# A change to a kernel

A Trainium2 kernel in raw Bass. Each change is traced through the code before it is run; then its result is given, and at the end why.

## The inputs

From the reference program:

~~~python
kernel_name = 'mk_cond_resid_d1_seqx_r8_198ce9'
_drawn_inputs = setup_inputs
def setup_inputs(seed: int=0):
    np.random.seed(seed)
    _w = jnp.asarray
    def _rec_inputs():
        import jax
        import jax.numpy as jnp
        _rk = jax.random.key(seed)
        x = 7.22e-05 + 1 * jax.random.normal(jax.random.fold_in(_rk, 1), (32, 128, 128), jnp.float32)
        _lenS = 128 - jax.random.randint(jax.random.fold_in(_rk, 7), (32,), 0, max(1, 128 // 4) + 1, jnp.int32)
        _lenS2 = 128 - jax.random.randint(jax.random.fold_in(_rk, 8), (32,), 0, max(1, 128 // 4) + 1, jnp.int32)
        cond_8 = -0.104238 + 1.01173 * jax.random.normal(jax.random.fold_in(_rk, 11), (32, 8), jnp.float32)
        return (x, cond_8)
    x, cond_8 = _rec_inputs()
    def _L0_cond_setup():
        import jax, jax.numpy as jnp
        import numpy as np
        TOP_K = 2
        NUM_MOE_LAYERS = 12
        def _gemma_mlp(x, gate_w, up_w, down_w):
            g = jnp.einsum('bsh,hi->bsi', x, gate_w)
            u = jnp.einsum('bsh,hi->bsi', x, up_w)
            return jnp.einsum('bsi,ih->bsh', jax.nn.gelu(g, approximate=True) * u, down_w)
        key = jax.random.key(seed)
        ks = jax.random.split(key, 8)
        B, S, H, I, E = (32, 32, 128, 512, 8)
        std = 0.02
        return {'x': jax.random.normal(ks[0], (B, S, H), jnp.float32), 'router_logits': jax.random.normal(ks[1], (B, E), jnp.float32), 'skill_gate': jax.random.normal(ks[2], (E, H, I), jnp.float32) * std, 'skill_up': jax.random.normal(ks[3], (E, H, I), jnp.float32) * std, 'skill_down': jax.random.normal(ks[4], (E, I, H), jnp.float32) * std, 'shared_gate': jax.random.normal(ks[5], (H, I), jnp.float32) * std, 'shared_up': jax.random.normal(ks[6], (H, I), jnp.float32) * std, 'shared_down': jax.random.normal(ks[7], (I, H), jnp.float32) * std}
    _L0_cond_all = _L0_cond_setup()
    _L0_cond_in = {k: v for k, v in _L0_cond_all.items() if k in ('skill_gate', 'skill_up', 'skill_down', 'shared_gate', 'shared_up', 'shared_down')}
    del _L0_cond_all
    return {'x': x, 'cond_8': cond_8, 'L0_cond_skill_gate': _L0_cond_in['skill_gate'], 'L0_cond_skill_up': _L0_cond_in['skill_up'], 'L0_cond_skill_down': _L0_cond_in['skill_down'], 'L0_cond_shared_gate': _L0_cond_in['shared_gate'], 'L0_cond_shared_up': _L0_cond_in['shared_up'], 'L0_cond_shared_down': _L0_cond_in['shared_down']}
def setup_inputs(seed=0):
    import zlib
    import numpy as np
    out = dict(_drawn_inputs(seed))
    spreads = {}
    factors = {'cond_8': 7.115,
     'L0_cond_skill_gate': 6.409,
     'L0_cond_skill_up': 6.323,
     'L0_cond_skill_down': 6.326,
     'L0_cond_shared_gate': 4.734,
     'L0_cond_shared_up': 4.652,
     'L0_cond_shared_down': 4.649}
    for name, (base, spread) in spreads.items():
        noise = np.random.default_rng([zlib.crc32(name.encode()), seed]).standard_normal(out[name].shape)
        drawn = base * np.exp(spread * noise) if base else spread * noise
        out[name] = jnp.asarray(drawn.astype(out[name].dtype))
    for name, factor in factors.items():
        out[name] = (out[name] * factor).astype(out[name].dtype)
    return out
~~~

## The kernel

This version passes the check below. Lines that stand in the diff are not repeated here, as marked.

~~~python
from contextlib import ExitStack
import concourse.bass as bass
from concourse import mybir
ALU = mybir.AluOpType
ACT = mybir.ActivationFunctionType
AX = mybir.AxisListType
F32 = mybir.dt.float32
F16 = mybir.dt.float16
BF16 = mybir.dt.bfloat16
I32 = mybir.dt.int32
U32 = mybir.dt.uint32
RMAX = bass.bass_isa.ReduceOp.max
P = 128
TOP_K = 2
NUM_MOE_LAYERS = 12
EXP_SHIFT = 24
SCALE_FIELD = 204
# ... lines 18 to 24 stand in the diff
    W = shared.shape[1]
    I = W // 3
    C = I // P
    GR = 512 // S
    G = B // GR
    GN = GR * S
# ... lines 31 to 37 stand in the diff
            return ctx.enter_context(nc.sbuf_tensor(name, shape, dt))
        def ps(name, shape, dt=F32):
# ... lines 40 to 57 stand in the diff
        h_hi = sb("h_hi", [P, 4, GN], F16)
        h_lo = sb("h_lo", [P, 4, GN], F16)
        NS = 3 + G + 3
        XC, KC = 3, 3 + G
        n_part = sb("n_part", [P, NS], F32)
        n_all = sb("n_all", [P, NS], F32)
        e_half = sb("e_half", [P, NS], U32)
        s_bits = sb("s_bits", [P, NS], I32)
        i_bits = sb("i_bits", [P, NS], I32)
        sc = s_bits[:, :].bitcast(F32)
        inv = i_bits[:, :].bitcast(F32)
        prod = sb("prod", [P, 4], F32)
        T = G * C + B * TOP_K
        gate_sc = sb("gate_sc", [P, T], F32)
        factor = sb("factor", [P, T], F32)
        sh_inv = sb("sh_inv", [P, G], F32)
        sk_inv = sb("sk_inv", [P, B], F32)
        tmp_g = sb("tmp_g", [P, 2, G], F32)
        tmp_k = sb("tmp_k", [P, 2, G], F32)
        logits = sb("logits", [B, E], F32)
        neg_max = sb("neg_max", [B, 1], F32)
        expv = sb("expv", [B, E], F32)
        expsum = sb("expsum", [B, 1], F32)
        rsum = sb("rsum", [B, 1], F32)
        probs = sb("probs", [B, E], F32)
        top_v = sb("top_v", [B, 8], F32)
        top_i = sb("top_i", [B, 8], U32)
        pair = sb("pair", [B, 1], F32)
        rpair = sb("rpair", [B, 1], F32)
# ... lines 87 to 106 stand in the diff
        sh_in = sem("sh_in")
        sk_in = [sem(f"sk_in{n}") for n in range(SQ_GROUPS)]
        zeroed = sem("zeroed")
        consts = sem("consts")
        r_negmax = sem("r_negmax")
        r_exp = sem("r_exp")
        r_step = sem("r_step")
        r_spread = sem("r_spread")
# ... lines 115 to 121 stand in the diff
        s_step = sem("s_step")
        scaled = sem("scaled")
        tab_sh = sem("tab_sh")
        tab_sk = sem("tab_sk")
        t_step = sem("t_step")
        x_hi_ok = sem("x_hi_ok")
        x_lo_ok = sem("x_lo_ok")
        sh_hi_ok = sem("sh_hi_ok")
        sh_lo_ok = sem("sh_lo_ok")
        sk_hi_ok = sem("sk_hi_ok")
        sk_lo_ok = sem("sk_lo_ok")
        gu_ready = sem("gu_ready")
        gelu_ready = sem("gelu_ready")
# ... lines 135 to 156 stand in the diff
            nc.gpsimd.memset(ones_col[:, :], 1.0).then_inc(consts, 1)
            nc.gpsimd.memset(ones32[:, :], 1.0).then_inc(consts, 1)
# ... lines 159 to 192 stand in the diff
            act.wait_ge(cond_in, 16)
# ... lines 194 to 238 stand in the diff
            nc.vector.tensor_reduce(neg_max[:, :], logits[:, :], AX.X, ALU.max, negate=True).then_inc(r_negmax, 1)
            dve.wait_ge(r_exp, 1)
            nc.vector.reciprocal(rsum[:, :], expsum[:, :]).then_inc(r_step, 1)
            dve.wait_ge(r_step, 1)
            nc.vector.tensor_scalar(probs[:, :], expv[:, :], rsum[:, 0:1], None, ALU.mult).then_inc(r_step, 1)
            dve.wait_ge(r_step, 2)
            nc.vector.max(top_v[:, :], probs[:, :]).then_inc(r_step, 1)
            dve.wait_ge(r_step, 3)
            nc.vector.max_index(top_i[:, :], top_v[:, :], probs[:, :]).then_inc(r_step, 1)
            nc.vector.tensor_tensor(pair[:, :], top_v[:, 0:1], top_v[:, 1:2], ALU.add).then_inc(r_step, 1)
            dve.wait_ge(r_step, 5)
            nc.vector.tensor_copy(route[:, TOP_K:], top_i[:, 0:TOP_K]).then_inc(r_step, 1)
            nc.vector.reciprocal(rpair[:, :], pair[:, :]).then_inc(r_step, 1)
            dve.wait_ge(r_step, 7)
            nc.vector.tensor_scalar(w_raw[:, :], top_v[:, 0:TOP_K], rpair[:, 0:1], None, ALU.mult).then_inc(r_step, 1)
            dve.wait_ge(r_step, 8)
            nc.vector.tensor_scalar(w_live[:, :], w_raw[:, :], 1.0 / NUM_MOE_LAYERS, None, ALU.mult).then_inc(r_step, 1)
            dve.wait_ge(r_step, 9)
            nc.vector.scalar_tensor_tensor(out=route[:, 0:TOP_K], in0=w_raw[:, :], scalar=1.0 - 1.0 / NUM_MOE_LAYERS,
                                           in1=w_live[:, :], op0=ALU.mult, op1=ALU.add).then_inc(r_step, 1)
# ... lines 259 to 265 stand in the diff
                                        ALU.logical_shift_right).then_inc(s_step, 1)
                dve.wait_ge(s_step, batch + 1)
                nc.vector.tensor_scalar(i_bits[:, a:b], e_half[:, a:b], ONE_EXP, INV_FIELD * ONE_EXP,
                                        ALU.mult, ALU.add)
                nc.vector.tensor_scalar(s_bits[:, a:b], e_half[:, a:b], -ONE_EXP, SCALE_FIELD * ONE_EXP,
                                        ALU.mult, ALU.add).then_inc(scaled, 1)
# ... lines 272 to 278 stand in the diff
                ix, sx = inv[:, XC + a:XC + b], sc[:, XC + a:XC + b]
                n_g = b - a
                nc.vector.tensor_scalar(gate_sc[:, a * C:b * C].rearrange("p (j c) -> p j c", c=C),
                                        ix.unsqueeze(2).broadcast_to([P, n_g, C]), inv[:, 0:1], None, ALU.mult).then_inc(t_step, 1)
                nc.vector.tensor_scalar(factor[:, a * C:b * C].rearrange("p (j c) -> p j c", c=C),
                                        sx.unsqueeze(2).broadcast_to([P, n_g, C]), HIDDEN_SHIFT, sc[:, 0:1],
                                        ALU.mult, ALU.mult).then_inc(t_step, 1)
                nc.vector.tensor_scalar(tmp_g[:, 0, a:b], ix, inv[:, 1:2], 1.0 / HIDDEN_SHIFT,
                                        ALU.mult, ALU.mult).then_inc(t_step, 1)
                dve.wait_ge(t_step, 4 * n + 3)
# ... lines 289 to 316 stand in the diff
            nc.vector.tensor_reduce(n_part[:, XC:XC + 1], norm_w[:, NRM_X0:NRM_SH], AX.X, ALU.max).then_inc(n_max, 1)
            dve.wait_ge(norms, 2)
            nc.vector.tensor_reduce(n_part[:, XC + 1:KC], norm_x.rearrange("p (j r) -> p j r", r=GR), AX.X,
                                    ALU.max).then_inc(n_max, 1)
            scales(0, 0, XC + 1)
# ... lines 322 to 329 stand in the diff
            shared_tables(1, 1, G)
# ... lines 331 to 361 stand in the diff
                                            ALU.mult, ALU.mult).then_inc(t_step, 1)
                    nc.vector.tensor_scalar(tmp_k[:, 1, :], sx, HIDDEN_SHIFT, sc[:, KC:KC + 1], ALU.mult, ALU.mult).then_inc(t_step, 1)
                    per_g = GR * TOP_K
                    sk_gsc = gate_sc[:, SH_STEPS:].rearrange("p (j m) -> p j m", m=per_g)
                    nc.vector.tensor_scalar(sk_gsc, ix.unsqueeze(2).broadcast_to([P, G, per_g]), inv[:, KC:KC + 1], None,
                                            ALU.mult).then_inc(t_step, 1)
                    dve.wait_ge(t_step, 11)
                    nc.vector.tensor_tensor(factor[:, SH_STEPS:].rearrange("p (j m) -> p j m", m=per_g),
                                            tmp_k[:, 1, :].unsqueeze(2).broadcast_to([P, G, per_g]),
                                            wexp[:, :, :].rearrange("p (j r) k -> p j (r k)", r=GR), ALU.mult)
                    nc.vector.scalar_tensor_tensor(out=sk_inv[:, :].rearrange("p (j r) -> p j r", r=GR),
                                                   in0=tmp_k[:, 0, :].unsqueeze(2).broadcast_to([P, G, GR]),
# ... lines 374 to 492 stand in the diff
    import concourse.bacc as bacc
    from concourse.bass_utils import run_bass_kernel_spmd
    x, cond = np.asarray(x), np.ascontiguousarray(cond_8)
    sg, su, sd = np.asarray(L0_cond_skill_gate), np.asarray(L0_cond_skill_up), np.asarray(L0_cond_skill_down)
    hg, hu, hd = np.asarray(L0_cond_shared_gate), np.asarray(L0_cond_shared_up), np.asarray(L0_cond_shared_down)
    B, S, H = x.shape
    E, _, I = sg.shape
    C = I // 128
    xT = np.ascontiguousarray(x.transpose(2, 0, 1).reshape(H, B * S))
    skills = np.ascontiguousarray(np.concatenate(
# ... lines 503 to 512 stand in the diff
~~~

## The check

Each version is built for the chip and then run in the instruction-level simulator with its race detector on. The run must end, and the outputs must be finite and agree with the reference within bounds. A version can fail by a data race, a semaphore race, a deadlock, NaN or inf, wrong values, a read of memory that it has not written, or a refusal by the build. The simulator fills memory that was never written with NaN and refuses most reads of bytes that still belong to an earlier tile. The race detector takes semaphore waits and drains, with what follows from them, as order. Queue order serves between TensorE's matmuls and transposes, except in the row-tile case below; on another engine it does not order a compute instruction's write after an earlier compute instruction's read, whatever the distance. It also counts as data races, when nothing orders them, two engines on one PSUM bank and 32-partition quadrant, reads included; two matmuls from different row tiles of one tiling mode into one bank and quadrant; and two Pool instructions in which different Q7 cores both read or both write the same 16 partitions, the cores being counted from each operand's start partition. A wait on an engine's compute instruction covers its earlier compute instructions. Most reads of SBUF or PSUM bytes last written under another tensor's name are refused, padding included.

## Change 1, to the kernel above

~~~diff
--- before.py
+++ after.py
@@ -18,7 +18,7 @@
 INV_FIELD = 254 - SCALE_FIELD
 ONE_EXP = float(2 ** 23)
 HIDDEN_SHIFT = float(2.0 ** -45)
-def build(nc, xT, cond, skills, shared, outT):
+def build(nc, xT, xS, cond, skills, shared, outS):
     B, E = cond.shape
     H = xT.shape[0]
     S = xT.shape[1] // B
@@ -31,7 +31,8 @@
     assert H == P and S == P and I == GN and C == 4 and G == 8 and E == 8
     SQ_GROUPS = 4
     EG = E // SQ_GROUPS
-    GATE, UP, DOWN = 0, I, 2 * I
+    W6 = 6
+    GATE, UP, DOWN = 0, 2, 4
     ctx = ExitStack()
     with ctx:
         def sb(name, shape, dt):
@@ -40,18 +41,16 @@
             return ctx.enter_context(nc.psum_tensor(name, shape, dt))
         def sem(name):
             return ctx.enter_context(nc.semaphore(name))
-        acc = sb("acc", [P, B * S], F32)
+        xT32 = sb("xT32", [P, B * S], F32)
+        acc = sb("acc", [P, B * H], F32)
         x_hi = sb("x_hi", [P, B * S], F16)
         x_lo = sb("x_lo", [P, B * S], F16)
         wsh32 = sb("wsh32", [P, W], F32)
-        wsh_hi = sb("wsh_hi", [P, W], F16)
-        wsh_lo = sb("wsh_lo", [P, W], F16)
+        wsh = sb("wsh", [P, W6, I], F16)
         wsk32 = sb("wsk32", [P, E * W], F32)
-        wsk_hi = sb("wsk_hi", [P, E * W], F16)
-        wsk_lo = sb("wsk_lo", [P, E * W], F16)
+        wsk = sb("wsk", [P, E * W6, I], F16)
         sq_x = sb("sq_x", [P, B * S], BF16)
-        sq_sh = sb("sq_sh", [P, W], BF16)
-        sq_sk = sb("sq_sk", [P, 2 * EG * W], BF16)
+        sq_w = sb("sq_w", [P, EG * W], BF16)
         ones_col = sb("ones_col", [P, 1], BF16)
         gel = sb("gel", [P, 2, GN], F32)
         h32 = sb("h32", [P, 3, GN], F32)
@@ -87,20 +86,21 @@
         w_raw = sb("w_raw", [B, TOP_K], F32)
         w_live = sb("w_live", [B, TOP_K], F32)
         route = sb("route", [B, 2 * TOP_K], F32)
-        ident = sb("ident", [B, B], F32)
+        ident = sb("ident", [P, P], F32)
         ones32 = sb("ones32", [B, P], F32)
         spread = sb("spread", [B, B, 2 * TOP_K], F32)
         wexp = sb("wexp", [P, B, TOP_K], F32)
         eoff = sb("eoff", [1, B * TOP_K], I32)
         g_ps = [ps(f"g_ps{k}", [P, GN]) for k in range(2)]
         u_ps = [ps(f"u_ps{k}", [P, GN]) for k in range(2)]
-        sh_out = ps("sh_out", [P, GN])
-        row_out = [ps(f"row_out{k}", [P, GN]) for k in range(2)]
-        norm_w = ps("norm_w", [P, 512])
+        out_ps = [ps(f"out_ps{k}", [P, 2, 2 * H]) for k in range(2)]
+        hT_ps = [ps(f"hT_ps{k}", [P, GN]) for k in range(2)]
         NRM_X0, NRM_SH, NRM_SK = 0, GR, GR + 3 * C
         NRM = NRM_SK + E * 3 * C
-        norm_x = row_out[0][:, 0:B - GR]
-        routed = row_out[1][:, 0:2 * TOP_K * B].rearrange("p (b q) -> p b q", b=B)
+        norm_w = hT_ps[0]
+        norm_x = hT_ps[1][:, 0:B - GR]
+        route_bc = hT_ps[1][:, B:B + 2 * TOP_K * B]
+        routed = route_bc.rearrange("p (b q) -> p b q", b=B)
         cond_in = sem("cond_in")
         x0_in = sem("x0_in")
         xr_in = sem("xr_in")
@@ -115,7 +115,6 @@
         r_routed = sem("r_routed")
         r_table = sem("r_table")
         sq_act = sem("sq_act")
-        sq_pool = sem("sq_pool")
         norms = sem("norms")
         n_max = sem("n_max")
         n_red = sem("n_red")
@@ -135,22 +134,32 @@
         h_ready = sem("h_ready")
         hi_ready = sem("hi_ready")
         lo_ready = sem("lo_ready")
-        down_done = sem("down_done")
+        hT_ready = sem("hT_ready")
+        skill_hi = sem("skill_hi")
+        skill_lo = sem("skill_lo")
+        bank_done = sem("bank_done")
+        row_done = sem("row_done")
+        xS_in = sem("xS_in")
         added = sem("added")
+        half_added = sem("half_added")
         stored = sem("stored")
         SH_STEPS = G * C
         block = ctx.enter_context(nc.Block())
         @block.sync
         def _(sp):
+            def load_skills(n):
+                sp.dma_start(wsk32[:, n * EG * W:(n + 1) * EG * W], skills[:, n * EG * W:(n + 1) * EG * W]).then_inc(sk_in[n], 16)
             sp.dma_start(logits[:, :], cond).then_inc(cond_in, 16)
-            sp.dma_start(acc[:, 0:GN], xT[:, 0:GN]).then_inc(x0_in, 16)
+            sp.dma_start(xT32[:, 0:GN], xT[:, 0:GN]).then_inc(x0_in, 16)
             sp.dma_start(wsh32[:, :], shared).then_inc(sh_in, 16)
-            sp.dma_start(acc[:, GN:], xT[:, GN:]).then_inc(xr_in, 16)
-            for n in range(SQ_GROUPS):
-                sp.dma_start(wsk32[:, n * EG * W:(n + 1) * EG * W], skills[:, n * EG * W:(n + 1) * EG * W]).then_inc(sk_in[n], 16)
+            sp.dma_start(xT32[:, GN:], xT[:, GN:]).then_inc(xr_in, 16)
+            load_skills(0)
+            sp.dma_start(acc[:, :], xS).then_inc(xS_in, 16)
+            for n in range(1, SQ_GROUPS):
+                load_skills(n)
             with sp.Fori(0, G) as j:
-                sp.wait_ge(added, GR * j + (G + GR))
-                sp.dma_start(outT[:, bass.ds(j * GN, GN)], acc[:, bass.ds(j * GN, GN)]).then_inc(stored, 16)
+                sp.wait_ge(added, GR * j + (2 * G + GR))
+                sp.dma_start(outS[:, bass.ds(j * GN, GN)], acc[:, bass.ds(j * GN, GN)]).then_inc(stored, 16)
             sp.wait_ge(stored, 16 * G)
         @block.gpsimd
         def _(pool):
@@ -159,34 +168,19 @@
             nc.gpsimd.memset(ident[:, :], 0.0).then_inc(zeroed, 1)
             pool.wait_ge(zeroed, 1)
             nc.gpsimd.affine_select(out=ident[:, :], in_=ident[:, :], compare_op=ALU.not_equal, fill=1.0, base=0,
-                                    pattern=[[-1, B]], channel_multiplier=1).then_inc(consts, 1)
+                                    pattern=[[-1, P]], channel_multiplier=1).then_inc(consts, 1)
             def reduce_norms(batch, a, b):
                 pool.wait_ge(n_max, batch + 1)
                 nc.gpsimd.partition_all_reduce(n_all[:, a:b], n_part[:, a:b], P, RMAX).then_inc(n_red, 1)
-            def square(n):
-                pool.wait_ge(sk_in[n], 16)
-                if n >= 2:
-                    pool.wait_ge(norms, 2 + n - 1)
-                w = wsk32[:, n * EG * W:(n + 1) * EG * W]
-                o = (n % 2) * EG * W
-                nc.gpsimd.tensor_tensor(sq_sk[:, o:o + EG * W], w, w, ALU.mult).then_inc(sq_pool, 1)
             def low_part(t, k3, k4):
                 pool.wait_ge(hi_ready, t + 1)
                 nc.gpsimd.tensor_tensor(h_lo[:, k4, :], h32[:, k3, :], h_hi[:, k4, :], ALU.subtract).then_inc(lo_ready, 1)
             reduce_norms(0, 0, XC + 1)
             reduce_norms(1, XC + 1, KC)
-            square(0)
             for t in range(SH_STEPS):
                 low_part(t, t % 3, t % 4)
-                if t % C == C - 1 and 0 < t // C < SQ_GROUPS:
-                    square(t // C)
                 if t == C * SQ_GROUPS:
                     reduce_norms(2, KC, NS)
-            with pool.Fori(0, (B * TOP_K - 4) // 12) as i:
-                for s in range(12):
-                    low_part(SH_STEPS + 12 * i + s, (SH_STEPS + s) % 3, s % 4)
-            for t in range(B * TOP_K - 4, B * TOP_K):
-                low_part(SH_STEPS + t, (SH_STEPS + t) % 3, t % 4)
         @block.scalar
         def _(act):
             act.wait_ge(r_negmax, 1)
@@ -194,45 +188,64 @@
             nc.scalar.activation(expv[:, :], logits[:, :], ACT.Exp, bias=neg_max[:, 0:1],
                                  accum_out=expsum[:, :]).then_inc(r_exp, 1)
             act.wait_ge(x0_in, 16)
-            nc.scalar.activation(sq_x[:, 0:GN], acc[:, 0:GN], ACT.Square).then_inc(sq_act, 1)
+            nc.scalar.activation(sq_x[:, 0:GN], xT32[:, 0:GN], ACT.Square).then_inc(sq_act, 1)
             act.wait_ge(sh_in, 16)
-            nc.scalar.activation(sq_sh[:, :], wsh32[:, :], ACT.Square).then_inc(sq_act, 1)
+            nc.scalar.activation(sq_w[:, 0:W], wsh32[:, :], ACT.Square).then_inc(sq_act, 1)
             act.wait_ge(xr_in, 16)
-            nc.scalar.activation(sq_x[:, GN:], acc[:, GN:], ACT.Square).then_inc(sq_act, 1)
+            nc.scalar.activation(sq_x[:, GN:], xT32[:, GN:], ACT.Square).then_inc(sq_act, 1)
             def x_high(j):
-                nc.scalar.activation(x_hi[:, bass.ds(j * GN, GN)], acc[:, bass.ds(j * GN, GN)], ACT.Copy,
+                nc.scalar.activation(x_hi[:, bass.ds(j * GN, GN)], xT32[:, bass.ds(j * GN, GN)], ACT.Copy,
                                      scale=sc[:, bass.ds(XC + j, 1)]).then_inc(x_hi_ok, 1)
             def gelu(t, k, table, n):
                 act.wait_ge(gu_ready, t + 1)
                 act.wait_ge(table, n)
                 nc.scalar.activation(gel[:, k, :], g_ps[k][:, :], ACT.Gelu_apprx_tanh,
                                      scale=gate_sc[:, bass.ds(t, 1)]).then_inc(gelu_ready, 1)
+            def square_skills(n):
+                act.wait_ge(sk_in[n], 16)
+                act.wait_ge(norms, 1 if n == 0 else 2 + n)
+                nc.scalar.activation(sq_w[:, :], wsk32[:, n * EG * W:(n + 1) * EG * W], ACT.Square).then_inc(sq_act, 1)
             act.wait_ge(scaled, 1)
             x_high(0)
             for q in range(3):
-                nc.scalar.activation(wsh_hi[:, q * I:(q + 1) * I], wsh32[:, q * I:(q + 1) * I], ACT.Copy,
+                nc.scalar.activation(wsh[:, 2 * q, :], wsh32[:, q * I:(q + 1) * I], ACT.Copy,
                                      scale=sc[:, q:q + 1]).then_inc(sh_hi_ok, 1)
-            act.wait_ge(scaled, 2)
             for c in range(C):
                 gelu(c, c % 2, tab_sh, 1)
+                if c == 0:
+                    act.wait_ge(scaled, 2)
                 x_high(1 + c)
-            with act.Fori(1, SQ_GROUPS) as j:
+            square_skills(0)
+            for j in range(1, SQ_GROUPS):
                 for c in range(C):
                     gelu(j * C + c, c % 2, tab_sh, 2)
-                x_high(j + C)
+                    if c == 1:
+                        x_high(j + C)
+                square_skills(j)
             with act.Fori(SQ_GROUPS, G) as j:
+                w = wsk32[:, :].rearrange("p (e w) -> p e w", e=E)[:, bass.ds((j - SQ_GROUPS) * EG, EG), :]
+                split = wsk[:, :, :].rearrange("p (e m) i -> p e m i", e=E)[:, bass.ds((j - SQ_GROUPS) * EG, EG), :, :]
                 for c in range(C):
                     gelu(j * C + c, c % 2, tab_sh, 2)
                     if c < 3:
                         act.wait_ge(scaled, 3)
-                        o = (j - SQ_GROUPS) * (EG * W)
-                        hi = wsk_hi[:, bass.ds(o, EG * W)].rearrange("p (e w) -> p e w", e=EG)
-                        w = wsk32[:, bass.ds(o, EG * W)].rearrange("p (e w) -> p e w", e=EG)
-                        nc.scalar.activation(hi[:, :, c * I:(c + 1) * I], w[:, :, c * I:(c + 1) * I], ACT.Copy,
+                        nc.scalar.activation(split[:, :, 2 * c, :], w[:, :, c * I:(c + 1) * I], ACT.Copy,
                                              scale=sc[:, KC + c:KC + c + 1]).then_inc(sk_hi_ok, 1)
-            with act.Fori(0, B) as b:
-                for k in range(TOP_K):
-                    gelu(b * TOP_K + (SH_STEPS + k), k, tab_sk, 1)
+            def skill_high(u, k, k4):
+                act.wait_ge(hT_ready, u + 1)
+                nc.scalar.copy(h_hi[:, k4, :], hT_ps[k][:, :]).then_inc(skill_hi, 1)
+            gelu(SH_STEPS, 0, tab_sk, 1)
+            gelu(SH_STEPS + 1, 1, tab_sk, 1)
+            skill_high(0, 0, 0)
+            gelu(SH_STEPS + 2, 0, tab_sk, 1)
+            skill_high(1, 1, 1)
+            gelu(SH_STEPS + 3, 1, tab_sk, 1)
+            with act.Fori(0, B // 2 - 1) as i:
+                for v in range(4):
+                    skill_high(4 * i + (2 + v), v % 2, (2 + v) % 4)
+                    gelu(4 * i + (SH_STEPS + 4 + v), v % 2, tab_sk, 1)
+            for v in range(2):
+                skill_high(B * TOP_K - 2 + v, v, 2 + v)
         @block.vector
         def _(dve):
             dve.wait_ge(cond_in, 16)
@@ -259,7 +272,7 @@
             dve.wait_ge(r_step, 10)
             dve.wait_ge(consts, 3)
             for q in range(2 * TOP_K):
-                nc.vector.tensor_scalar(spread[:, :, q], ident[:, :], route[:, q:q + 1], None, ALU.mult).then_inc(r_spread, 1)
+                nc.vector.tensor_scalar(spread[:, :, q], ident[0:B, 0:B], route[:, q:q + 1], None, ALU.mult).then_inc(r_spread, 1)
             def scales(batch, a, b):
                 dve.wait_ge(n_red, batch + 1)
                 nc.vector.tensor_scalar(e_half[:, a:b], n_all[:, a:b].bitcast(U32), EXP_SHIFT, None,
@@ -272,7 +285,7 @@
                 dve.wait_ge(scaled, batch + 1)
             def x_low(j):
                 dve.wait_ge(x_hi_ok, j + 1)
-                nc.vector.scalar_tensor_tensor(out=x_lo[:, bass.ds(j * GN, GN)], in0=acc[:, bass.ds(j * GN, GN)],
+                nc.vector.scalar_tensor_tensor(out=x_lo[:, bass.ds(j * GN, GN)], in0=xT32[:, bass.ds(j * GN, GN)],
                                                scalar=sc[:, bass.ds(XC + j, 1)], in1=x_hi[:, bass.ds(j * GN, GN)],
                                                op0=ALU.mult, op1=ALU.subtract).then_inc(x_lo_ok, 1)
             def shared_tables(n, a, b):
@@ -289,28 +302,34 @@
                 nc.vector.tensor_scalar(tmp_g[:, 1, a:b], tmp_g[:, 0, a:b], inv[:, 2:3], None, ALU.mult).then_inc(t_step, 1)
                 dve.wait_ge(t_step, 4 * n + 4)
                 nc.vector.tensor_tensor(sh_inv[:, a:b], tmp_g[:, 1, a:b], gate_sc[:, a * C:b * C:C], ALU.mult).then_inc(tab_sh, 1)
-            def hidden(t, kp, k3, k4):
+            def hidden(t, kp, k3):
                 dve.wait_ge(gelu_ready, t + 1)
-                dve.wait_ge(gu_ready, t + 1)
+                nc.vector.scalar_tensor_tensor(out=h32[:, k3, :], in0=gel[:, kp, :], scalar=factor[:, bass.ds(t, 1)],
+                                               in1=u_ps[kp][:, :], op0=ALU.mult, op1=ALU.mult).then_inc(h_ready, 1)
+            def shared_step(t, kp, k3, k4):
                 if not isinstance(t, int) or t >= 3:
                     dve.wait_ge(lo_ready, t - 2)
-                nc.vector.scalar_tensor_tensor(out=h32[:, k3, :], in0=gel[:, kp, :], scalar=factor[:, bass.ds(t, 1)], in1=u_ps[kp][:, :],
-                                               op0=ALU.mult, op1=ALU.mult).then_inc(h_ready, 1)
+                hidden(t, kp, k3)
                 dve.wait_ge(h_ready, t + 1)
-                if not isinstance(t, int) or t >= 4:
-                    dve.wait_ge(down_done, t - 3)
                 nc.vector.tensor_copy(h_hi[:, k4, :], h32[:, k3, :]).then_inc(hi_ready, 1)
-            def add_group(j, wait):
-                dve.wait_ge(down_done, wait)
-                nc.vector.scalar_tensor_tensor(out=acc[:, bass.ds(j * GN, GN)], in0=sh_out[:, :],
-                                               scalar=sh_inv[:, bass.ds(j, 1)], in1=acc[:, bass.ds(j * GN, GN)],
+            def skill_low(u, k, k4):
+                dve.wait_ge(skill_hi, u + 1)
+                nc.vector.tensor_tensor(h_lo[:, k4, :], hT_ps[k][:, :], h_hi[:, k4, :], ALU.subtract).then_inc(skill_lo, 1)
+            def add_bank(j, m):
+                rows = acc[:, bass.ds(j * GN + m * 2 * H, 2 * H)].rearrange("p (r h) -> p r h", r=2)
+                dve.wait_ge(bank_done, 2 * j + m + 1)
+                nc.vector.scalar_tensor_tensor(out=rows, in0=out_ps[m][:, :, 0:H], scalar=sh_inv[:, bass.ds(j, 1)], in1=rows,
+                                               op0=ALU.mult, op1=ALU.add).then_inc(half_added, 1)
+                dve.wait_ge(half_added, 2 * j + m + 1)
+                nc.vector.scalar_tensor_tensor(out=rows, in0=out_ps[m][:, :, H:], scalar=sh_inv[:, bass.ds(j, 1)], in1=rows,
                                                op0=ALU.mult, op1=ALU.add).then_inc(added, 1)
-            def add_row(b, k, wait):
-                dve.wait_ge(down_done, wait)
-                if isinstance(b, int) and b == 0:
-                    dve.wait_ge(added, G)
-                nc.vector.scalar_tensor_tensor(out=acc[:, bass.ds(b * S, S)], in0=row_out[k][:, 0:S],
-                                               scalar=sk_inv[:, bass.ds(b, 1)], in1=acc[:, bass.ds(b * S, S)],
+            def add_row(b, k):
+                row = acc[:, bass.ds(b * H, H)]
+                dve.wait_ge(row_done, b + 1)
+                nc.vector.scalar_tensor_tensor(out=row, in0=out_ps[k][:, 0, 0:H], scalar=sk_inv[:, bass.ds(b, 1)], in1=row,
+                                               op0=ALU.mult, op1=ALU.add).then_inc(half_added, 1)
+                dve.wait_ge(half_added, b + (2 * G + 1))
+                nc.vector.scalar_tensor_tensor(out=row, in0=out_ps[k][:, 0, H:], scalar=sk_inv[:, bass.ds(b, 1)], in1=row,
                                                op0=ALU.mult, op1=ALU.add).then_inc(added, 1)
             dve.wait_ge(norms, 1)
             nc.vector.tensor_reduce(n_part[:, 0:XC], norm_w[:, NRM_SH:NRM_SK].rearrange("p (q c) -> p q c", q=3), AX.X, ALU.max)
@@ -322,8 +341,8 @@
             x_low(0)
             for q in range(3):
                 dve.wait_ge(sh_hi_ok, q + 1)
-                nc.vector.scalar_tensor_tensor(out=wsh_lo[:, q * I:(q + 1) * I], in0=wsh32[:, q * I:(q + 1) * I],
-                                               scalar=sc[:, q:q + 1], in1=wsh_hi[:, q * I:(q + 1) * I],
+                nc.vector.scalar_tensor_tensor(out=wsh[:, 2 * q + 1, :], in0=wsh32[:, q * I:(q + 1) * I],
+                                               scalar=sc[:, q:q + 1], in1=wsh[:, 2 * q, :],
                                                op0=ALU.mult, op1=ALU.subtract).then_inc(sh_lo_ok, 1)
             shared_tables(0, 0, 1)
             scales(1, XC + 1, KC)
@@ -331,31 +350,32 @@
             dve.wait_ge(tab_sh, 2)
             dve.wait_ge(r_routed, 1)
             nc.vector.tensor_copy(wexp[:, :, :], routed[:, :, 0:TOP_K]).then_inc(r_table, 1)
-            nc.vector.tensor_scalar(eoff[:, :].rearrange("p (b k) -> p b k", b=B), routed[0:1, :, TOP_K:], float(W), None,
+            nc.vector.tensor_scalar(eoff[:, :].rearrange("p (b k) -> p b k", b=B), routed[0:1, :, TOP_K:], float(W6), None,
                                     ALU.mult).then_inc(r_table, 1)
             for t in range(SH_STEPS):
                 j, c = t // C, t % C
-                hidden(t, t % 2, t % 3, t % 4)
+                shared_step(t, t % 2, t % 3, t % 4)
                 if j == 0:
                     x_low(1 + c)
-                elif c == C - 1 and j + C < G:
+                elif c == 2 and j + C < G:
                     x_low(j + C)
                 if c == 1 and j > 0:
-                    add_group(j - 1, C * j)
+                    if j == 1:
+                        dve.wait_ge(xS_in, 16)
+                    add_bank(j - 1, 0)
+                    add_bank(j - 1, 1)
                 if t == C * SQ_GROUPS:
                     dve.wait_ge(norms, 2 + SQ_GROUPS)
                     nc.vector.tensor_reduce(n_part[:, KC:NS], norm_w[:, NRM_SK:NRM].rearrange("p (e q c) -> p q e c", e=E, q=3),
                                             AX.XY, ALU.max).then_inc(n_max, 1)
                     scales(2, KC, NS)
                 if j >= SQ_GROUPS and c < 3:
-                    n = 3 * (j - SQ_GROUPS) + c
-                    o = (j - SQ_GROUPS) * (EG * W)
-                    hi = wsk_hi[:, o:o + EG * W].rearrange("p (e w) -> p e w", e=EG)[:, :, c * I:(c + 1) * I]
-                    lo = wsk_lo[:, o:o + EG * W].rearrange("p (e w) -> p e w", e=EG)[:, :, c * I:(c + 1) * I]
-                    w = wsk32[:, o:o + EG * W].rearrange("p (e w) -> p e w", e=EG)[:, :, c * I:(c + 1) * I]
-                    dve.wait_ge(sk_hi_ok, n + 1)
-                    nc.vector.scalar_tensor_tensor(out=lo, in0=w, scalar=sc[:, KC + c:KC + c + 1], in1=hi,
-                                                   op0=ALU.mult, op1=ALU.subtract).then_inc(sk_lo_ok, 1)
+                    n, e = j - SQ_GROUPS, (j - SQ_GROUPS) * EG
+                    split = wsk[:, e * W6:(e + EG) * W6, :].rearrange("p (e m) i -> p e m i", e=EG)
+                    w = wsk32[:, e * W:(e + EG) * W].rearrange("p (e w) -> p e w", e=EG)[:, :, c * I:(c + 1) * I]
+                    dve.wait_ge(sk_hi_ok, 3 * n + c + 1)
+                    nc.vector.scalar_tensor_tensor(out=split[:, :, 2 * c + 1, :], in0=w, scalar=sc[:, KC + c:KC + c + 1],
+                                                   in1=split[:, :, 2 * c, :], op0=ALU.mult, op1=ALU.subtract).then_inc(sk_lo_ok, 1)
                 if t == SH_STEPS - 3:
                     ix, sx = inv[:, XC:KC], sc[:, XC:KC]
                     nc.vector.tensor_scalar(tmp_k[:, 0, :], ix, inv[:, KC + 1:KC + 2], 1.0 / HIDDEN_SHIFT,
@@ -374,119 +394,146 @@
                                                    scalar=inv[:, KC + 2:KC + 3], in1=sk_gsc[:, :, 0:GR],
                                                    op0=ALU.mult, op1=ALU.mult).then_inc(tab_sk, 1)
                     dve.wait_ge(tab_sk, 1)
-            for b in range(B):
-                for k in range(TOP_K):
-                    t = b * TOP_K + k + SH_STEPS
-                    hidden(t, t % 2, t % 3, t % 4)
-                    if k == 1:
-                        if b == 0:
-                            add_group(G - 1, SH_STEPS)
-                        else:
-                            add_row(b - 1, (b - 1) % 2, SH_STEPS + TOP_K * b)
-            add_row(B - 1, (B - 1) % 2, SH_STEPS + TOP_K * B)
+            dve.wait_ge(lo_ready, SH_STEPS)
+            hidden(SH_STEPS, 0, 0)
+            hidden(SH_STEPS + 1, 1, 1)
+            add_bank(G - 1, 0)
+            add_bank(G - 1, 1)
+            skill_low(0, 0, 0)
+            hidden(SH_STEPS + 2, 0, 0)
+            skill_low(1, 1, 1)
+            hidden(SH_STEPS + 3, 1, 1)
+            with dve.Fori(0, B // 2 - 1) as i:
+                for v in range(4):
+                    skill_low(4 * i + (2 + v), v % 2, (2 + v) % 4)
+                    hidden(4 * i + (SH_STEPS + 4 + v), v % 2, v % 2)
+                    if v % 2:
+                        add_row(2 * i + v // 2, v // 2)
+            for v in range(2):
+                skill_low(B * TOP_K - 2 + v, v, 2 + v)
+            for v in range(2):
+                add_row(B - 2 + v, v)
         @block.tensor
         def _(pe):
-            def product(out, w_hi, w_lo, v_hi, v_lo, start, stop):
-                nc.tensor.matmul(out, w_hi, v_hi, start=start, stop=False)
-                nc.tensor.matmul(out, w_hi, v_lo, start=False, stop=False)
-                return nc.tensor.matmul(out, w_lo, v_hi, start=False, stop=stop)
             def norm_columns(out, sq):
                 for c in range(out.shape[1]):
                     last = nc.tensor.matmul(out[:, c:c + 1], sq[:, c * P:(c + 1) * P], ones_col[:, :], start=True, stop=True)
                 return last
             def norms_skills(n):
-                pe.wait_ge(sq_pool, n + 1)
+                pe.wait_ge(sq_act, n + 4)
                 m = EG * 3 * C
-                norm_columns(norm_w[:, NRM_SK + n * m:NRM_SK + (n + 1) * m], sq_sk[:, (n % 2) * EG * W:]).then_inc(norms, 1)
+                norm_columns(norm_w[:, NRM_SK + n * m:NRM_SK + (n + 1) * m], sq_w[:, :]).then_inc(norms, 1)
             def gate_up_shared(t, j, c, kp):
                 if not isinstance(t, int) or t >= 2:
                     pe.wait_ge(h_ready, t - 1)
                 xh, xl = x_hi[:, bass.ds(j * GN, GN)], x_lo[:, bass.ds(j * GN, GN)]
-                for out, o in ((g_ps[kp], GATE), (u_ps[kp], UP)):
-                    a = o + c * P
-                    last = product(out[:, :], wsh_hi[:, a:a + P], wsh_lo[:, a:a + P], xh, xl, True, True)
+                for out, m in ((g_ps[kp], GATE), (u_ps[kp], UP)):
+                    w_hi, w_lo = wsh[:, m, c * P:(c + 1) * P], wsh[:, m + 1, c * P:(c + 1) * P]
+                    nc.tensor.matmul(out[:, :], w_hi, xh, start=True, stop=False)
+                    nc.tensor.matmul(out[:, :], w_hi, xl, start=False, stop=False)
+                    last = nc.tensor.matmul(out[:, :], w_lo, xh, start=False, stop=True)
                 last.then_inc(gu_ready, 1)
-            def down_shared(t, c, k4):
-                pe.wait_ge(hi_ready, t + 1)
-                pe.wait_ge(lo_ready, t + 1)
-                a = DOWN + c * P
-                product(sh_out[:, :], wsh_hi[:, a:a + P], wsh_lo[:, a:a + P], h_hi[:, k4, :], h_lo[:, k4, :],
-                        c == 0, c == C - 1).then_inc(down_done, 1)
-            def gate_up_skill(b, k):
-                e = pe.value_load(eoff[0:1, bass.ds(b * TOP_K + k, 1)], min_val=0, max_val=(E - 1) * W)
-                pe.wait_ge(h_ready, b * TOP_K + (SH_STEPS + k - 1))
-                xh, xl = x_hi[:, bass.ds(b * S, S)], x_lo[:, bass.ds(b * S, S)]
-                for out, o in ((g_ps[k], GATE), (u_ps[k], UP)):
-                    for c in range(C):
-                        a = e + (o + c * P)
-                        last = product(out[:, c * S:(c + 1) * S], wsk_hi[:, bass.ds(a, P)], wsk_lo[:, bass.ds(a, P)],
-                                       xh, xl, True, True)
-                last.then_inc(gu_ready, 1)
-            def down_skill(b, k, par, free=None):
-                t = b * TOP_K + (SH_STEPS + k)
-                k4 = (TOP_K * par + k) % 4
-                e = pe.value_load(eoff[0:1, bass.ds(b * TOP_K + k, 1)], min_val=0, max_val=(E - 1) * W)
+            def down(out, hi, lo, w_pair, first, final):
+                nc.tensor.matmul(out, hi, w_pair, start=first, stop=final, skip_group_check=True)
+                return nc.tensor.matmul(out[:, 0:H], lo, w_pair[:, 0, :], start=False, stop=final, skip_group_check=True)
+            def down_shared(t, c, k4, free=None):
                 if free is not None:
                     pe.wait_ge(added, free)
                 pe.wait_ge(hi_ready, t + 1)
                 pe.wait_ge(lo_ready, t + 1)
+                w_pair = wsh[:, DOWN:DOWN + 2, c * P:(c + 1) * P]
+                for r in range(GR):
+                    last = down(out_ps[r // 2][:, r % 2, :], h_hi[:, k4, r * S:(r + 1) * S], h_lo[:, k4, r * S:(r + 1) * S],
+                                w_pair, c == 0 and r % 2 == 0, c == C - 1)
+                    if c == C - 1 and r % 2:
+                        last.then_inc(bank_done, 1)
+            def gate_up_skill(b, k):
+                e = pe.value_load(eoff[0:1, bass.ds(b * TOP_K + k, 1)], min_val=0, max_val=(E - 1) * W6)
+                pe.wait_ge(h_ready, b * TOP_K + (SH_STEPS + k - 1))
+                xh, xl = x_hi[:, bass.ds(b * S, S)], x_lo[:, bass.ds(b * S, S)]
+                for out, m in ((g_ps[k], GATE), (u_ps[k], UP)):
+                    w_hi, w_lo = wsk[:, bass.ds(e + m, 1), :], wsk[:, bass.ds(e + (m + 1), 1), :]
+                    nc.tensor.matmul(out[:, :], xh, w_hi, start=True, stop=False)
+                    nc.tensor.matmul(out[:, :], xl, w_hi, start=False, stop=False)
+                    last = nc.tensor.matmul(out[:, :], xh, w_lo, start=False, stop=True)
+                last.then_inc(gu_ready, 1)
+            def turn_skill(u, k):
+                pe.wait_ge(h_ready, u + (SH_STEPS + 1))
+                if not isinstance(u, int) or u >= 2:
+                    pe.wait_ge(skill_lo, u - 1)
                 for c in range(C):
-                    a = e + (DOWN + c * P)
-                    last = product(row_out[par][:, 0:S], wsk_hi[:, bass.ds(a, P)], wsk_lo[:, bass.ds(a, P)],
-                                   h_hi[:, k4, c * S:(c + 1) * S], h_lo[:, k4, c * S:(c + 1) * S],
-                                   k == 0 and c == 0, k == TOP_K - 1 and c == C - 1)
-                last.then_inc(down_done, 1)
+                    last = nc.tensor.transpose(hT_ps[k][:, c * S:(c + 1) * S], h32[:, k, c * P:(c + 1) * P], ident[:, :])
+                last.then_inc(hT_ready, 1)
+            def down_skill(b, k, par, free=None):
+                u = b * TOP_K + k
+                k4 = (TOP_K * par + k) % 4
+                e = pe.value_load(eoff[0:1, bass.ds(b * TOP_K + k, 1)], min_val=0, max_val=(E - 1) * W6)
+                if free is not None:
+                    pe.wait_ge(added, free)
+                pe.wait_ge(skill_hi, u + 1)
+                pe.wait_ge(skill_lo, u + 1)
+                for c in range(C):
+                    last = down(out_ps[par][:, 0, :], h_hi[:, k4, c * S:(c + 1) * S], h_lo[:, k4, c * S:(c + 1) * S],
+                                wsk[:, bass.ds(e + DOWN, 2), c * P:(c + 1) * P], k == 0 and c == 0,
+                                k == TOP_K - 1 and c == C - 1)
+                if k == TOP_K - 1:
+                    last.then_inc(row_done, 1)
             pe.wait_ge(consts, 3)
             pe.wait_ge(sq_act, 1)
             norm_columns(norm_w[:, NRM_X0:NRM_SH], sq_x[:, 0:GN])
             pe.wait_ge(sq_act, 2)
-            norm_columns(norm_w[:, NRM_SH:NRM_SK], sq_sh[:, :]).then_inc(norms, 1)
+            norm_columns(norm_w[:, NRM_SH:NRM_SK], sq_w[:, 0:W]).then_inc(norms, 1)
             pe.wait_ge(sq_act, 3)
             norm_columns(norm_x, sq_x[:, GN:]).then_inc(norms, 1)
             pe.wait_ge(r_spread, 2 * TOP_K)
-            nc.tensor.matmul(row_out[1][:, 0:2 * TOP_K * B], ones32[:, :], spread[:, :, :].rearrange("p b q -> p (b q)"),
+            nc.tensor.matmul(route_bc, ones32[:, :], spread[:, :, :].rearrange("p b q -> p (b q)"),
                              start=True, stop=True).then_inc(r_routed, 1)
             pe.wait_ge(x_hi_ok, 1)
             pe.wait_ge(x_lo_ok, 1)
-            pe.wait_ge(sh_hi_ok, 3)
-            pe.wait_ge(sh_lo_ok, 3)
+            pe.wait_ge(sh_hi_ok, 2)
+            pe.wait_ge(sh_lo_ok, 2)
             for c in range(C):
                 gate_up_shared(c, 0, c, c % 2)
+                if c == 2:
+                    pe.wait_ge(sh_hi_ok, 3)
+                    pe.wait_ge(sh_lo_ok, 3)
                 if c >= 2:
                     down_shared(c - 2, c - 2, c - 2)
-            pe.wait_ge(n_max, 2)
-            norms_skills(0)
-            def group(j):
+            def group(j, n=None):
                 pe.wait_ge(x_hi_ok, j + 1)
                 pe.wait_ge(x_lo_ok, j + 1)
                 for c in range(C):
                     t = j * C + c
                     gate_up_shared(t, j, c, c % 2)
-                    if c == 2:
-                        pe.wait_ge(added, j)
-                    down_shared(t - 2, (c - 2) % C, (c - 2) % 4)
-            for j in range(1, SQ_GROUPS):
-                group(j)
-                norms_skills(j)
-            with pe.Fori(SQ_GROUPS, G) as j:
+                    down_shared(t - 2, (c - 2) % C, (c - 2) % 4, 2 * j if c == 2 else None)
+                    if c == 0 and n is not None:
+                        norms_skills(n)
+            pe.wait_ge(n_max, 2)
+            for j in range(1, SQ_GROUPS + 1):
+                group(j, j - 1)
+            with pe.Fori(SQ_GROUPS + 1, G) as j:
                 group(j)
             pe.wait_ge(r_table, 2)
-            pe.wait_ge(sk_hi_ok, 12)
-            pe.wait_ge(sk_lo_ok, 12)
-            for k in range(TOP_K):
-                gate_up_skill(0, k)
-                down_shared(SH_STEPS - 2 + k, C - 2 + k, C - 2 + k)
+            pe.wait_ge(sk_hi_ok, 3 * SQ_GROUPS)
+            pe.wait_ge(sk_lo_ok, 3 * SQ_GROUPS)
+            gate_up_skill(0, 0)
+            down_shared(SH_STEPS - 2, C - 2, C - 2)
+            gate_up_skill(0, 1)
+            turn_skill(0, 0)
+            down_shared(SH_STEPS - 1, C - 1, C - 1)
             for k in range(TOP_K):
                 gate_up_skill(1, k)
-                down_skill(0, k, 0)
+                turn_skill(1 + k, (1 + k) % 2)
+                down_skill(0, k, 0, 2 * G if k == 0 else None)
             with pe.Fori(0, B // 2 - 1) as i:
-                b = i * 2 + 2
                 for par in range(2):
                     for k in range(TOP_K):
-                        gate_up_skill(b + par, k)
-                        down_skill(b + par - 1, k, 1 - par, b + (par + G - 2) if k == 0 else None)
+                        gate_up_skill(2 * i + (2 + par), k)
+                        turn_skill(4 * i + (3 + 2 * par + k), (1 + k) % 2)
+                        down_skill(2 * i + (1 + par), k, 1 - par, 2 * i + (2 * G + par) if k == 0 else None)
+            turn_skill(B * TOP_K - 1, 1)
             for k in range(TOP_K):
-                down_skill(B - 1, k, 1, G + B - 2)
+                down_skill(B - 1, k, 1, 2 * G + B - 2)
 def kernel(x, cond_8, L0_cond_skill_gate, L0_cond_skill_up, L0_cond_skill_down, L0_cond_shared_gate,
            L0_cond_shared_up, L0_cond_shared_down):
     import numpy as np
@@ -503,10 +550,11 @@
         [sg.transpose(1, 0, 2), su.transpose(1, 0, 2),
          sd.reshape(E, C, 128, H).transpose(2, 0, 1, 3).reshape(128, E, C * H)], axis=2).reshape(128, -1))
     shared = np.ascontiguousarray(np.concatenate([hg, hu, hd.reshape(C, 128, H).transpose(1, 0, 2).reshape(128, C * H)], axis=1))
-    arrays = {"xT": xT, "cond": cond, "skills": skills, "shared": shared}
+    xS = np.ascontiguousarray(x.transpose(1, 0, 2).reshape(S, B * H))
+    arrays = {"xT": xT, "xS": xS, "cond": cond, "skills": skills, "shared": shared}
     nc = bacc.Bacc("TRN2", target_bir_lowering=False, num_devices=1)
     aps = {n: nc.dram_tensor(n, a.shape, mybir.dt.from_np(a.dtype), kind="ExternalInput").ap() for n, a in arrays.items()}
-    outT = nc.dram_tensor("outT", xT.shape, F32, kind="ExternalOutput").ap()
-    build(nc, aps["xT"], aps["cond"], aps["skills"], aps["shared"], outT)
-    got = run_bass_kernel_spmd(nc, [arrays], core_ids=[0]).results[0]["outT"]
-    return np.ascontiguousarray(got.reshape(H, B, S).transpose(1, 2, 0))
+    outS = nc.dram_tensor("outS", xS.shape, F32, kind="ExternalOutput").ap()
+    build(nc, aps["xT"], aps["xS"], aps["cond"], aps["skills"], aps["shared"], outS)
+    got = run_bass_kernel_spmd(nc, [arrays], core_ids=[0]).results[0]["outS"]
+    return np.ascontiguousarray(got.reshape(S, B, H).transpose(1, 0, 2))
~~~

### Trace

1. Inventory, in the diff's order.
 - Signature gains `xS` and `outS`. `W6 = 6`; `GATE, UP, DOWN = 0, 2, 4`.
 - SBUF: new `xT32`, `acc` is now [P, B*H], `wsh` and `wsk` interleave hi and lo, one `sq_w`, and `ident` grows to [P, P].
 - PSUM: `g_ps` x2, `u_ps` x2, `out_ps` x2, `hT_ps` x2. `norm_w` is `hT_ps[0]`; `norm_x` and `route_bc` are both in `hT_ps[1]`.
 - Semaphores: `sq_pool` and `down_done` go; `hT_ready`, `skill_hi`, `skill_lo`, `bank_done`, `row_done`, `xS_in`, `half_added` come.
 - SP loads `xT32` and `acc` and stores `outS`. Pool drops squares and skill low parts.
 - ACT takes skill squares and `skill_high`.
 - DVE gets `shared_step`, `skill_low`, `add_bank`, and two-part `add_row`.
 - PE gets token-major skills, `turn_skill`, and paired down products.
 - The host supplies `xS` and reads `outS`.

2. Space. B=32, S=H=128, W=1536, EG=2. SBUF grows by 16384 (`xT32`) less 9216 (three square buffers of 3072+12288 become 6144), plus 384 for `ident`. The large buffers, `acc` through `h_lo`, sum to 192512 bytes, and the printed small ones add roughly 5000, below about 208 KiB. In PSUM, `out_ps` has 2*256*4 = 2048 bytes, so eight tensors fill eight banks exactly.

3. Bank `hT_ps[0]`, as `norm_w`. PE writes the X0 and SH columns and increments `norms` to 1. DVE reads them after `dve.wait_ge(norms, 1)`. Does PE return to that bank too early? The next PE write is `norms_skills(0)`, behind `pe.wait_ge(n_max, 2)`. The two increments of `n_max` follow the DVE reads, so that is ordered. DVE's last read waits for `norms` 6, and the first `turn_skill(0, 0)` waits for `h_ready` 33, which follows that read on DVE and `n_max` 3. This bank holds up.

4. Bank `hT_ps[1]`. `norm_x = hT_ps[1][:, 0:B - GR]` is columns 0..27 and `route_bc = hT_ps[1][:, B:B + 2 * TOP_K * B]` is columns 32..159. Columns are disjoint, but both lie in one 2 KiB bank, on all four quadrants. Previously they were in `row_out[0]` and `row_out[1]`, two banks.
 - PE: `norm_columns(norm_x, sq_x[:, GN:]).then_inc(norms, 1)` takes `norms` to 2. Next is `pe.wait_ge(r_spread, 2 * TOP_K)`, then the matmul into `route_bc`.
 - DVE: `dve.wait_ge(norms, 2)`, then `tensor_reduce(n_part[:, XC + 1:KC], norm_x...)` with `.then_inc(n_max, 1)`.
 Question: does anything put the reduce before the route matmul? The four `r_spread` increments belong to the `spread` loop, which stands on DVE before `dve.wait_ge(norms, 1)`. They therefore precede the reduce and say nothing about its completion. PE's first `n_max` wait comes much later, before group 1. In the other direction, could the reduce be after the route matmul? It waits only for `norms` 2, which the preceding norm matmul supplies; `r_routed` is awaited later on DVE. So neither order exists. The Trainium skill's PSUM page says a TensorE write and a VectorE read in one bank and quadrant collide even at disjoint columns. This is an unordered pair on every schedule.

5. Square buffer. `square_skills(0)` waits for `norms` 1, covering PE's reads of `sq_w[:, 0:W]`. For n=1 it waits for 3, reached after `norms_skills(0)` in group 1, and for n=3 it waits for 5. PE waits `sq_act` n+4: 4, 5, 6, 7 against three early squares plus one per group. ACT produces number n after group n's gelus, and PE consumes it after the first step of group n+1. No cycle appears.

6. Removed `down_done` wait on `h_hi`. Shared step t rewrites slot t%4, last read by `down_shared(t-4)`. DVE waits `gelu_ready` t+1, which follows `gu_ready` t+1. PE issues `gate_up_shared(t)` after `down_shared(t-3)`; matmuls complete in program order, so step t-4 is finished. At t=4, the gate product of group 1 follows `down_shared(1)`. Pool's `h_lo` write follows `hi_ready` t+1. The removed direct `gu_ready` wait is covered through `gelu_ready`.

7. Skill buffers. `turn_skill(u)` is issued after `down_skill` for u-2 at steady state, so `hT_ready` u+1 covers slot u-4's readers. For u=0 and 1 the slots were last read by `down_shared(28)` and `(29)`, both earlier. `turn_skill(u)` waits `skill_lo` u-1 for u≥2, protecting the bank from both readers. `hidden(SH_STEPS + 2, 0, 0)` rewrites `h32[:, 0]` after `skill_low(0)`, whose wait follows transpose 0. A middle trip i=5 gives `skill_low(22)` before `hidden(SH_STEPS + 24)`, the same two-slot spacing. The last trip i=14 reaches u=61 and the tail does 62 and 63.

8. Output accumulation. `down_shared` starts an `out_ps` bank once, at c=0 and r even; the r odd slice finds clear bits and overwrites. Its lo matmul without start lands where the hi matmul set bits. Group j waits `added` 2j before the new start, after both banks of group j-1 were read. Row 0 waits 16, row 1 waits 16, row 2 waits 17, and row 31 waits 46; each covers the earlier reader of its own bank. SP's first store waits 20, that is, 16 bank additions plus four rows; its last waits 48. DVE's same-address second add waits on `half_added` before reading.

9. Arrangement of values. The shared down product takes h as stationary, [hidden, token], giving [token, H] to match `xS`. Skill gate/up gives [token, I], and the fp32 transposes with a 128-wide identity turn it to [hidden, token]. `eoff` scales by 6 and indexes the `wsk` slab axis; the highest is 42+4 with length 2, ending at 48. The shapes agree.

10. Weighing. The later pipeline shows no fault in the printed lines. The pair in step 4 is early, certain and independent of data: the route matmul and the `norm_x` reduce touch one bank with no semaphore path either way. The forecast is a data race reported on `hT_ps[1]`.

Verdict before the run: it fails with a data race (chance of passing: 5 in 100).

### Result

The version failed with a data race.

~~~text
PsumBankConflict: PSUM bank conflict (core 0): DVE READ(hT_ps1) and the earlier PE WRITE(hT_ps1) both use PSUM bank 7, partitions 0-31, and nothing orders them: the earlier instruction is PE instruction #45 and engine DVE is only synchronized with PE instructions through #44.
Prior Instruction I-937 :  PE Matmult wait:S[r_spread]>=4 out=[dt.float32@hT_ps1_set+32:[[512, 128], [1, 128]]] in=[dt.float32@spread_set:[[128, 32], [1, 128]], dt.float32@ones32_set:[[128, 32], [1, 128]]] start_tensor_calc=True stop_tensor_calc=True tile_size=(32, 128) tile_position=(0, 0)  update:S[r_routed]++1
Current Instruction I-450 : DVE TensorReduce wait:S[norms]>=2 out=[dt.float32@n_part_set+4:[[14, 128], [1, 7]]] in=[dt.float32@hT_ps1_set:[[512, 128], [4, 7], [1, 4]]] op=AluOpType.max axis=AxisListType.X  update:S[n_max]++1
~~~

## Trying a fix

Step 4 found it: PE instruction #45 writes `route_bc` in bank 7 after only `r_spread` 4, while the DVE reduce of `norm_x` knows PE through #44, `norms` 2. PE must await that reduce's increment, `n_max` 2, before the route matmul.

~~~diff
--- before.py
+++ after.py
@@ -487,4 +487,5 @@
             norm_columns(norm_x, sq_x[:, GN:]).then_inc(norms, 1)
             pe.wait_ge(r_spread, 2 * TOP_K)
+            pe.wait_ge(n_max, 2)
             nc.tensor.matmul(route_bc, ones32[:, :], spread[:, :, :].rearrange("p b q -> p (b q)"),
                              start=True, stop=True).then_inc(r_routed, 1)
~~~

The second `n_max` increment sits on the `norm_x` reduce, so its read ends before PE writes `route_bc`. The reduce needs only `norms` 2, already issued by PE, and DVE asks for `r_routed` later, so no cycle forms. Later writes to bank 7 wait for `r_table` 2. No space changes. The remaining risk is a fault in the rewritten skill pipeline that this early stop hid; its printed waits and counts appear consistent. Chance of passing: 87 in 100.

The patched version passed the check.

The run confirms that the added wait orders the reduce before the route matmul. The version was not run on a chip. The patch cures the fault and gives up only the overlap of those two. The first gate product already waited for `x_lo_ok`, which comes after the reduce. The later `n_max` 2 wait is now redundant. Moving the `spread` loop behind the `norm_x` reduce would also serve, untested.

## Why change 1 failed

The rule that decides the case goes by PSUM bank and 32-partition quadrant, not by column. It comes from the check and from the PSUM page of the Trainium skill. Before the change, the separate banks `row_out[0]` and `row_out[1]` protected the pair. On the chip the result can be wrong if the two accesses overlap: that page gives error 1004 and wrong data for colliding readers.

The trace in hindsight. The forecast was right, and step 4 decided it with the exact pair, both missing orders and the right semaphores. Step 2 has three slips. It says "three square buffers" where two, `sq_sh` and `sq_sk`, become `sq_w`. Its 192512 bytes include `xT32`, which stands before `acc`; `acc` through `h_lo` alone sum to 176128. It also says the small buffers "add roughly 5000"; the printed declarations sum to about 3,600 bytes before any padding. None of the three changes the fit. The recounts of `added` (16, 16, 17, 46), the stores (20, 48), the slab end 48 and the last loop trip (61) agree with the code. The failing run settles the step 4 pair and stops before the later pipeline. The patched version keeps the pipeline of steps 5 to 9 as it was, so its pass supports those closures in the simulator.

To carry over. When scratch PSUM regions are merged or moved to free banks, list every engine's accesses per bank and quadrant, not per column, and require an order between any two accesses by different engines, reads against reads included. Then check that the wait that gives the order stands before the later access of the pair, not after it.
